# A change to a kernel

A Trainium2 kernel in raw Bass. Each change is traced through the code before it is run; then its result is given, and at the end why.

## The inputs

From the reference program:

~~~python
kernel_name = 'mk_hybrid_d2_jaxref_r8_49b8dd'
~~~

The reference program's inputs, by name, type and shape:

~~~text
L0_attn_a_x: float32 [4, 256, 256]
L0_attn_a_Wq: float32 [256, 256]
L0_attn_a_Wk: float32 [256, 256]
L0_attn_a_Wv: float32 [256, 256]
L0_attn_a_Wg: float32 [256, 256]
L0_attn_a_Wp: float32 [256, 256]
L0_attn_b_norm_scale: float32 [256]
L0_attn_b_conv_w: float32 [256, 1, 4]
L0_attn_b_conv_b: float32 [256]
L0_attn_b_in_proj_w: float32 [768, 256]
L0_attn_b_dt_bias: float32 [256]
L0_attn_b_head_mix: float32 [16, 16]
L0_attn_b_out_proj_w: float32 [256, 256]
L0_ffn_w_gate: float32 [256, 8]
L0_ffn_w1: float32 [8, 256, 512]
L0_ffn_w3: float32 [8, 256, 512]
L0_ffn_w2: float32 [8, 512, 256]
L1_attn_a_W_qkv: float32 [768, 256]
L1_attn_a_b_qkv: float32 [768]
L1_attn_a_W_out: float32 [256, 256]
L1_attn_a_b_out: float32 [256]
L1_attn_b_Wq: float32 [256, 2048]
L1_attn_b_Wk: float32 [256, 2048]
L1_attn_b_Wv: float32 [256, 2048]
L1_attn_b_Wa: float32 [256, 2048]
L1_attn_b_ba: float32 [2048]
L1_attn_b_Wb: float32 [256, 16]
L1_attn_b_bb: float32 [16]
L1_attn_b_Wg: float32 [256, 2048]
L1_attn_b_Wo: float32 [2048, 256]
L1_attn_b_qconv_w: float32 [2048, 4]
L1_attn_b_qconv_b: float32 [2048]
L1_attn_b_kconv_w: float32 [2048, 4]
L1_attn_b_kconv_b: float32 [2048]
L1_attn_b_vconv_w: float32 [2048, 4]
L1_attn_b_vconv_b: float32 [2048]
L1_attn_b_ln_g: float32 [128]
L1_attn_b_ln_b: float32 [128]
L1_ffn_w_ln1: float32 [256]
L1_ffn_wq: float32 [256, 256]
L1_ffn_bq: float32 [256]
L1_ffn_wk: float32 [256, 256]
L1_ffn_bk: float32 [256]
L1_ffn_wv: float32 [256, 256]
L1_ffn_bv: float32 [256]
L1_ffn_wo: float32 [256, 256]
L1_ffn_w_ln2: float32 [256]
L1_ffn_w_router: float32 [256, 8]
L1_ffn_w_gate_e: float32 [8, 256, 176]
L1_ffn_w_up_e: float32 [8, 256, 176]
L1_ffn_w_down_e: float32 [8, 176, 256]
L1_ffn_w_sh_gate: float32 [256, 704]
L1_ffn_w_sh_up: float32 [256, 704]
L1_ffn_w_sh_down: float32 [704, 256]
L1_ffn_w_sh_eg: float32 [256, 1]
~~~

## The kernel

This version passes the check below. Parts that the changes do not touch are left out, as marked.

~~~python
import numpy as np
import concourse.bass as bass
from concourse import mybir
from contextlib import ExitStack
FP32 = mybir.dt.float32
PART = mybir.dt.float32r
BF16 = mybir.dt.bfloat16
ALU = mybir.AluOpType
ACT = mybir.ActivationFunctionType
AX = mybir.AxisListType
P = 128
B, T, D = 4, 256, 256
# ... lines 13 to 15 left out
NB = 512
# ... lines 17 to 20 left out
class Chain:
    def __init__(self, engine, sem):
        self.engine, self.sem, self.count, self.base = engine, sem, 0, 0
    def then(self, instruction):
        self.count += 1
        instruction.then_inc(self.sem, 1)
        self.engine.wait_ge(self.sem, self.base + self.count)
class Core:
    def __init__(self, nc, ctx, args):
# ... lines 30 to 36 left out
        self.ident = sb("ident", [P, P])
        self.PS = ctx.enter_context(nc.psum_tensor("PS", [P, 8, NB], FP32))
# ... lines 39 to 41 left out
        self.core, self.nc, self.name = core, core.nc, name
# ... lines 43 to 57 left out
def setup(core):
    nc, s = core.nc, Stage(core, "setup")
    x_in, filled = s.sem("x_in"), s.sem("filled")
    with nc.Block() as block:
# ... lines 62 to 66 left out
        def _(pool):
            nc.gpsimd.memset(core.ident[:], 0.0).then_inc(filled, 1)
            pool.wait_ge(filled, 1)
            nc.gpsimd.affine_select(out=core.ident[:], in_=core.ident[:], compare_op=ALU.not_equal,
                                    fill=1.0, base=0, pattern=[[-1, P]],
# ... lines 72 to 83 left out
def norm(core, layer=True, rms_eps=None, weight=None):
    nc, X, XN, XT, PS = core.nc, core.X, core.XN, core.XT, core.PS
# ... lines 86 to 93 left out
    H = s.sb("H", [P, NT, D]) if rms_eps is not None else XN
    w_in, sumsq, rooted, scaled, turned, moved, chain_v = (s.sem(n) for n in (
        "w_in", "sumsq", "rooted", "scaled", "turned", "moved", "chain_v"))
    src = X if layer else XN
    with nc.Block() as block:
# ... lines 99 to 105 left out
        def _(dve):
            c = Chain(dve, chain_v)
# ... lines 108 to 127 left out
            else:
                c.then(last)
                c.then(nc.vector.tensor_tensor(rms[:], mv[:, :, 0], mv[:, :, 0], ALU.mult))
                nc.vector.tensor_tensor(rms[:], rms[:], mv[:, :, 1], ALU.add).then_inc(sumsq, 1)
# ... lines 132 to 163 left out
        def _(pe):
            pe.wait_ge(scaled, 1)
            for k in range(KD):
                for q in range(2):
                    for i in range(4):
                        last = nc.tensor.transpose(PS[:, 2 * k + q, i * P:(i + 1) * P],
                                                   H[:, 4 * q + i, k * P:(k + 1) * P], core.ident[:])
                    last.then_inc(turned, 1)
    s.end()
def linear_attention(core):
    nc, a, X, XT, PS = core.nc, core.a, core.X, core.XT, core.PS
# ... lines 175 to 185 left out
    with nc.Block() as block:
# ... lines 187 to 258 left out
        def _(pool):
            for b in range(B):
                pool.wait_ge(s_ev, b + 1)
                for j in range(2):
                    v = ST[:, b % 2, j, j * P:(j + 1) * P]
                    last = nc.gpsimd.affine_select(out=v, in_=v, compare_op=ALU.is_ge, fill=0.0, base=0,
# ... lines 265 to 267 left out
        def _(dve):
# ... lines 269 to 276 left out
            for i in range(NT):
                dve.wait_ge(y_mm, i + 1)
                nc.vector.tensor_tensor(X[:, i, :], PS[:, 4 + i % 4, 0:D], X[:, i, :],
                                        ALU.add).then_inc(y_ev, 1)
    s.end()
def top2(core, s, dve, c, p, weights, rank):
    nc = core.nc
    bc = lambda t: t[:].unsqueeze(2).broadcast_to([P, NT, E])
# ... lines 285 to 289 left out
    for r in range(2):
        c.then(nc.vector.tensor_reduce(m[:], src[:], AX.X, ALU.max))
        c.then(nc.vector.tensor_tensor(eq[:], src[:], bc(m), ALU.is_equal))
        c.then(nc.vector.tensor_tensor(eq[:], eq[:], rank[:].unsqueeze(1).broadcast_to([P, NT, E]), ALU.mult))
        c.then(nc.vector.tensor_reduce(m[:], eq[:], AX.X, ALU.max))
        c.then(nc.vector.tensor_tensor(oh[:, r], eq[:], bc(m), ALU.is_equal))
        if r == 0:
            c.then(nc.vector.scalar_tensor_tensor(rest[:], oh[:, 0], -2.0, src[:], ALU.mult, ALU.add))
            src = rest
    c.then(nc.vector.tensor_tensor(oh[:, 0], oh[:, 0], oh[:, 1], ALU.add))
    return nc.vector.tensor_tensor(weights, oh[:, 0], p[:], ALU.mult)
def moe(core, a="L0_ffn_"):
    nc, args, X, XT, PS = core.nc, core.a, core.X, core.XT, core.PS
    I = 512
# ... lines 304 to 326 left out
    g_in, r_mm, tanh_d, sub_d, exp_d, chain_v, route_d = (s.sem(n) for n in (
        "g_in", "r_mm", "tanh_d", "sub_d", "exp_d", "chain_v", "route_d"))
    w_in = [s.sem("w_in0"), s.sem("w_in1")]
    up_mm, silu_d, h_d, dn_mm, dn_d = (s.sem(n) for n in ("up_mm", "silu_d", "h_d", "dn_mm", "dn_d"))
    xh_d, xl_d, wh_d, wl_d, hh_d, hl_d = (s.sem(n) for n in ("xh_d", "xl_d", "wh_d", "wl_d", "hh_d", "hl_d"))
    G = NH * MI
    with nc.Block() as block:
# ... lines 334 to 350 left out
        def _(pe):
# ... lines 352 to 360 left out
            def expert(j, r, first):
                pe.wait_ge(wh_d, 2 * j + r + 1)
                pe.wait_ge(wl_d, 2 * j + r + 1)
                for n in range(NH):
                    for m in range(MI):
# ... lines 366 to 374 left out
                        last.then_inc(up_mm, 1)
# ... lines 376 to 393 left out
        def _(act):
# ... lines 395 to 409 left out
            def expert(j, r, first):
                for g in range(G):
                    act.wait_ge(up_mm, (2 * j + r) * G + g + 1)
# ... lines 413 to 450 left out
        def _(dve):
            c = Chain(dve, chain_v)
# ... lines 453 to 457 left out
            nc.vector.tensor_tensor(logit[:], logit[:], mx[:].unsqueeze(2).broadcast_to([P, NT, E]),
                                    ALU.subtract).then_inc(sub_d, 1)
            dve.wait_ge(exp_d, 1)
            c.then(nc.vector.tensor_reduce(mx[:], prob[:], AX.X, ALU.add))
            c.then(nc.vector.reciprocal(mx[:], mx[:]))
            c.then(nc.vector.tensor_tensor(prob[:], prob[:], mx[:].unsqueeze(2).broadcast_to([P, NT, E]), ALU.mult))
            c.then(top2(core, s, dve, c, prob, weight[:].rearrange("p e i -> p i e"), rank))
            def expert(j, r, first):
# ... lines 466 to 471 left out
                for i in range(NT):
                    dve.wait_ge(dn_mm, (2 * j + r) * NT + i + 1)
                    nc.vector.scalar_tensor_tensor(X[:, i, :], PS[:, 4 + i % 4, 0:D],
                                                   weight[:, bass.ds(2 * j + r, 1), i], X[:, i, :],
                                                   ALU.mult, ALU.add).then_inc(dn_d, 1)
# ... lines 477 to 482 left out
def conv_scan(core):
    nc, a, X, XN, XT, PS = core.nc, core.a, core.X, core.XN, core.XT, core.PS
# ... lines 485 to 488 left out
    C = T // CH
# ... lines 490 to 514 left out
    w_in, c_in, ready, conv_d, xc_d, mm, dt_ev, rot_v, rot_s, g_ev, sp1, dt_d, clip_d, exp_d, cexp, fin, mix_mm, mix_d, y_mm, y_ev, chain_v, chain_p, swap_d, res_d = (
        s.sem(n) for n in (
            "w_in", "c_in", "ready", "conv_d", "xc_d", "mm", "dt_ev", "rot_v", "rot_s", "g_ev", "sp1", "dt_d", "clip_d",
            "exp_d", "cexp", "fin", "mix_mm", "mix_d", "y_mm", "y_ev", "chain_v", "chain_p", "swap_d", "res_d"))
# ... lines 519 to 524 left out
    with nc.Block() as block:
# ... lines 526 to 539 left out
        def _(pool):
# ... lines 541 to 554 left out
            nc.gpsimd.tensor_tensor(X[:], X[:], XN[:], ALU.add).then_inc(res_d, 1)
        @block.vector
        def _(dve):
            c = Chain(dve, chain_v)
# ... lines 559 to 564 left out
            for tau in range(TAPS):
                for k in range(KD):
# ... lines 567 to 570 left out
                    else:
                        last = nc.vector.scalar_tensor_tensor(o, x, CW[:, k, tau:tau + 1], o, ALU.mult, ALU.add)
# ... lines 573 to 576 left out
            c.then(nc.vector.tensor_reduce(IM[:], core.ident[:].rearrange("p (h d) -> p d h", d=HD), AX.X, ALU.add))
            dve.wait_ge(w_in, 64)
            for k in range(KD):
                c.then(nc.vector.tensor_tensor(KM[:, k].rearrange("p (m d) -> p m d", d=HD),
                                               HM[:, k].unsqueeze(2).broadcast_to([P, HEADS, HD]),
                                               IM[:].unsqueeze(1).broadcast_to([P, HEADS, HD]), ALU.mult))
            trig = lambda q: TRIG[:, q].unsqueeze(1).broadcast_to([P, NB // T, T])
            two = lambda t: t.rearrange("p (b t) -> p b t", t=T)
            for g, (i, m, n) in enumerate(JOBS):
# ... lines 586 to 589 left out
                if i == 3:
# ... lines 591 to 594 left out
                    nc.vector.tensor_tensor(o, o, VS[:, r], ALU.add).then_inc(rot_s, 1)
            dve.wait_ge(sp1, 2)
            c.then(nc.vector.tensor_tensor(flat(DT), flat(A1), flat(A2), ALU.add))
            c.then(nc.vector.tensor_scalar(flat(DT), flat(DT), 1e-3, 2.0, ALU.max, ALU.min))
            c.then(nc.vector.tensor_tensor_scan(flat(A1), KEEP[:], flat(DT), 0.0, ALU.mult, ALU.add))
            c.then(nc.vector.tensor_scalar(flat(A1), flat(A1), 20.0, 0.0, ALU.min, ALU.max))
            nc.vector.tensor_tensor(chunks(A2), chunks(A1), chunks(A1)[:, :, 0:1].broadcast_to([P, ROWS * C, CH]),
# ... lines 602 to 606 left out
            c.then(nc.vector.tensor_tensor_scan(ck(0), KEEPC[:], ck(2), 0.0, ALU.mult, ALU.add))
            c.then(nc.vector.tensor_scalar(ck(0), ck(0), 80.0, 0.0, ALU.min, ALU.max))
            c.then(nc.vector.tensor_tensor(CK[:, 1], CK[:, 0], CK[:, 0, :, 0:1].broadcast_to([P, ROWS, C]), ALU.subtract))
# ... lines 610 to 612 left out
            c.then(nc.vector.tensor_tensor_scan(flat(CUM), KEEP[:], flat(VR), 0.0, ALU.mult, ALU.add))
# ... lines 614 to 619 left out
            c.then(nc.vector.tensor_tensor_scan(ck(7), KEEPC[:], ck(6), 0.0, ALU.mult, ALU.add))
            c.then(nc.vector.tensor_tensor(ck(7), ck(7), ck(4), ALU.mult))
            dve.wait_ge(exp_d, 3)
            c.then(nc.vector.tensor_tensor(chunks(A1), chunks(A1), ck(7).unsqueeze(2).broadcast_to([P, ROWS * C, CH]),
                                           ALU.mult))
            nc.vector.tensor_tensor(flat(VR), flat(VR), flat(A1), ALU.add).then_inc(fin, 1)
# ... lines 626 to 632 left out
            for i in range(NT):
                dve.wait_ge(y_mm, i + 1)
                nc.vector.tensor_tensor(X[:, i, :], PS[:, 4 + i % 4, 0:D], X[:, i, :],
                                        ALU.add).then_inc(y_ev, 1)
        @block.scalar
        def _(act):
# ... lines 639 to 643 left out
            for g, (i, m, n) in enumerate(JOBS[:TILES]):
                act.wait_ge(mm, g + 1)
                cols = slice(n * NB, (n + 1) * NB)
                nc.scalar.activation(A2[:, m, cols], PS[:, g % 4, :], ACT.Abs, bias=DB[:, m:m + 1])
                nc.scalar.activation(A1[:, m, cols], PS[:, g % 4, :], ACT.Relu, bias=DB[:, m:m + 1]).then_inc(dt_ev, 1)
# ... lines 649 to 701 left out
def softmax_attention(core, q, k, v, bq, bk, bv, wo, bo, rope, swapped, dst):
    nc, XT, PS = core.nc, core.XT, core.PS
# ... lines 704 to 726 left out
    w_in, b_in, consts, mm, ev, rot, km_d, v_mm, v_ev, s_mm, max_d, exp_d, t_mm, t_ev, o_mm, o_ev, ot_mm, ot_ev, y_mm, y_ev, chain_v, chain_p, swap_d, bo_d, rs_d = (
        s.sem(n) for n in (
            "w_in", "b_in", "consts", "mm", "ev", "rot", "km_d", "v_mm", "v_ev", "s_mm", "max_d", "exp_d", "t_mm", "t_ev",
            "o_mm", "o_ev", "ot_mm", "ot_ev", "y_mm", "y_ev", "chain_v", "chain_p", "swap_d", "bo_d", "rs_d"))
# ... lines 731 to 750 left out
    with nc.Block() as block:
        @block.sync
        def _(sp):
# ... lines 754 to 763 left out
            row = lambda t: t.rearrange("(o n) -> o n", o=1).broadcast_to([P, D])
# ... lines 765 to 770 left out
        def _(pool):
# ... lines 772 to 774 left out
            c.then(nc.gpsimd.tensor_copy(IB[:], core.ident[:]))
            c.then(nc.gpsimd.affine_select(out=LOW[:], in_=LOW[:], compare_op=ALU.is_ge, fill=-1e30, base=0,
# ... lines 777 to 787 left out
            if bo is not None:
                pool.wait_ge(b_in, B_IN)
                nc.gpsimd.tensor_tensor(dst[:], dst[:], BV[:, 1].unsqueeze(1).broadcast_to([P, NT, D]),
                                        ALU.add).then_inc(bo_d, 1)
# ... lines 792 to 798 left out
        def _(pe):
# ... lines 800 to 833 left out
            def turn(u):
# ... lines 835 to 837 left out
                for i in range(4):
                    last = nc.tensor.transpose(PS[:, 3 + u % 2, i * P:(i + 1) * P],
                                               PR[:, u % 4, i * P:(i + 1) * P], core.ident[:])
# ... lines 841 to 863 left out
            for kk in range(KD):
                for n in range(NH):
                    for i in range(4):
                        last = nc.tensor.transpose(PS[:, 2 * kk + n, i * P:(i + 1) * P],
                                                   ON[:, 4 * n + i].rearrange("p h d -> p (h d)")[:, kk * P:(kk + 1) * P],
                                                   core.ident[:])
# ... lines 870 to 902 left out
        def _(dve):
            c = Chain(dve, chain_v)
            c.then(nc.vector.tensor_reduce(HMASK[:], core.ident[:].rearrange("p (h d) -> p h d", d=HD), AX.X, ALU.add))
            nc.vector.tensor_scalar(HMASK[:], HMASK[:], float(HD) ** -0.5, None, ALU.mult).then_inc(km_d, 1)
            if rope is not None:
# ... lines 908 to 910 left out
                trig = lambda x: TRIG[:, x].unsqueeze(1).broadcast_to([P, NB // T, T])
                for g, (i, m, n, cp) in enumerate(JOBS):
                    dve.wait_ge(mm, g + 1)
                    o = QK[:, i, m, n * NB:(n + 1) * NB]
                    if cp == 0:
                        nc.vector.scalar_tensor_tensor(two(o), two(PS[:, g % 4, :]), BC[:, i, m:m + 1], trig(0),
                                                       ALU.add, ALU.mult).then_inc(ev, 1)
                    else:
                        r = g // 2 % 2
                        nc.vector.scalar_tensor_tensor(two(RS[:, r]), two(PS[:, g % 4, :]), BS[:, i, m:m + 1], trig(1),
                                                       ALU.add, ALU.mult).then_inc(ev, 1)
                        dve.wait_ge(ev, g + 1)
                        nc.vector.tensor_tensor(o, o, RS[:, r], ALU.add).then_inc(rot, 1)
            else:
                dve.wait_ge(b_in, B_IN)
            for i in range(NT):
                dve.wait_ge(v_mm, i + 1)
                nc.vector.tensor_tensor(V[:, i, :, 0:HD], PS[:, 4 + i % 4, 0:D].rearrange("p (h d) -> p h d", d=HD),
                                        BV[:, 0].rearrange("p (h d) -> p h d", d=HD), ALU.add).then_inc(v_ev, 1)
# ... lines 930 to 942 left out
            def normalise(i):
# ... lines 944 to 946 left out
                nc.vector.tensor_tensor(ON[:, i], o[:, :, 0:HD],
                                        REC[:, i % 2].unsqueeze(2).broadcast_to([P, HEADS, HD]),
# ... lines 949 to 970 left out
            for i in range(NT):
                dve.wait_ge(y_mm, i + 1)
                nc.vector.tensor_tensor(dst[:, i, :], PS[:, 4 + i % 4, 0:D], dst[:, i, :],
                                        ALU.add).then_inc(y_ev, 1)
    s.end()
def routed_ffn(core):
    nc, a, X, XN, XT, PS = core.nc, core.a, core.X, core.XN, core.XT, core.PS
    I, SH = 176, 704
# ... lines 979 to 1006 left out
    g_in, r_mm, log_d, sub_d, exp_d, chain_v, route_d, wt_mm, wt_d, wt_out, res_d = (s.sem(n) for n in (
        "g_in", "r_mm", "log_d", "sub_d", "exp_d", "chain_v", "route_d", "wt_mm", "wt_d", "wt_out", "res_d"))
# ... lines 1009 to 1013 left out
    up_mm, silu_d, su_d, h_d, dn_mm, yt_ev, y_mm = (s.sem(n) for n in (
        "up_mm", "silu_d", "su_d", "h_d", "dn_mm", "yt_ev", "y_mm"))
# ... lines 1016 to 1024 left out
    def arrived(engine, sems, count, m):
        if m in GROUPS:
            engine.wait_ge(sems[GROUPS.index(m)], count(GROUPS.index(m)))
# ... lines 1028 to 1040 left out
    with nc.Block() as block:
        @block.sync
        def _(sp):
# ... lines 1044 to 1053 left out
            sp.wait_ge(wt_d, 1)
# ... lines 1055 to 1057 left out
            for i in range(len(GROUPS) - 1):
                if i > 2:
                    load(i)
                for m, lo, hi, r in PIECES:
                    if GROUPS[i] <= m < GROUPS[i + 1]:
                        sp.dma_start(CB[lo:hi, m, :], scratch[r:r + 1].rearrange("o i p -> o (i p)")
                                     .broadcast_to([hi - lo, N])).then_inc(r_in[i], 16)
# ... lines 1065 to 1068 left out
        def _(pool):
# ... lines 1070 to 1084 left out
            nc.gpsimd.tensor_tensor(X[:], X[:], XN[:], ALU.add).then_inc(res_d, 1)
            tiles(pool, tile, 0)
        @block.tensor
        def _(pe):
# ... lines 1089 to 1095 left out
            nc.tensor.transpose(PS[0:NT * R, 6, 0:P], weight[:].rearrange("p i r -> p (i r)"),
                                core.ident[:]).then_inc(wt_mm, 1)
            pe.wait_ge(wt_d, 1)
            pe.wait_ge(xh_d, 1)
            pe.wait_ge(xl_d, 1)
            def up(m, r, first):
                pe.wait_ge(uh_d, m + 1)
                pe.wait_ge(ul_d, m + 1)
                for n in range(NH):
# ... lines 1105 to 1113 left out
                    last.then_inc(up_mm, 1)
# ... lines 1115 to 1137 left out
            for i in range(NT):
                pe.wait_ge(yt_ev, KD * (i // 4 + 1))
                for k in range(KD):
                    last = nc.tensor.transpose(PS[:, 4 + i // 2, (i % 2) * D + k * P:(i % 2) * D + (k + 1) * P],
                                               YT[:, k, i * P:(i + 1) * P], core.ident[:])
# ... lines 1143 to 1145 left out
        def _(act):
# ... lines 1147 to 1153 left out
            act.wait_ge(wt_mm, 1)
            nc.scalar.copy(WT[:], PS[0:NT * R, 6, 0:P]).then_inc(wt_d, 1)
            def up_weights(m, r):
                if isinstance(m, int):
                    arrived(act, w_in, lambda i: 16, m)
                    if m >= 2:
                        act.wait_ge(up_mm, NH * m - NH)
                else:
                    act.wait_ge(up_mm, NH * m - NH)
                nc.scalar.copy(UW[0][:, r], W[:, bass.ds(m, 1), 0:UP].rearrange("p o n -> p (o n)")).then_inc(uh_d, 1)
            def tile(m, r):
# ... lines 1165 to 1168 left out
                for n in range(NH):
                    act.wait_ge(up_mm, NH * m + n + 1)
# ... lines 1171 to 1190 left out
        def _(dve):
            c = Chain(dve, chain_v)
# ... lines 1193 to 1199 left out
            nc.vector.tensor_tensor(logit[:], logit[:], mx[:].unsqueeze(2).broadcast_to([P, NT, E]),
                                    ALU.subtract).then_inc(sub_d, 1)
            dve.wait_ge(exp_d, 1)
            c.then(nc.vector.tensor_reduce(mx[:], prob[:], AX.X, ALU.add))
            c.then(nc.vector.reciprocal(mx[:], mx[:]))
            c.then(nc.vector.tensor_tensor(prob[:], prob[:], mx[:].unsqueeze(2).broadcast_to([P, NT, E]), ALU.mult))
            top2(core, s, dve, c, prob, weight[:, :, 0:E], rank).then_inc(route_d, 1)
            def tile(m, r):
# ... lines 1208 to 1210 left out
                for n in range(NH):
                    cols = slice(n * NB, (n + 1) * NB)
                    dve.wait_ge(up_mm, NH * m + n + 1)
                    nc.vector.tensor_tensor(SU[:, n, :], PS[:, 5 + 2 * n, :], CB[:, bass.ds(m, 1), cols]
# ... lines 1215 to 1222 left out
            for i in range(NT):
                dve.wait_ge(y_mm, i // 2 + 1)
                nc.vector.tensor_tensor(X[:, i, :], PS[:, 4 + i // 2, (i % 2) * D:(i % 2 + 1) * D], X[:, i, :], ALU.add)
    s.end()
def delta_attention(core):
    nc, a, X, XN, XT, PS = core.nc, core.a, core.X, core.XN, core.XT, core.PS
    H, HD, TAPS = 16, 128, 4
    BT, OC, C = 64, 32, 8
    NBLK, NO, NI = T // BT, BT // OC, OC // C
    NC = NO * NI
    BH = H * B
    SB_ = 4
    NS = BH // SB_
    WIN = BT + TAPS - 1
    NW = BH * BT // NB
    NR = 4
    PAIRS = C * (C + 1) // 2
    tri = lambda s: sum(C - r for r in range(s))
# ... lines 1241 to 1243 left out
    KQ = sb("KQ", [P, 2, NO, BH, OC])
    V = sb("V", [P, BH, BT])
    A = sb("A", [P, BH, BT])
    S = sb("S", [P, BH, HD])
    F = sb("F", [P, BH, 2, OC])
    M = sb("M", [P, 2, 2, BH, PAIRS])
    DD = sb("DD", [P, BH, PAIRS])
    DC = sb("DC", [P, BH, C + 1])
    DF = sb("DF", [P, BH, C + 1])
    AJ = sb("AJ", [P, BH, NI])
    AO = sb("AO", [P, BH])
    PJ = sb("PJ", [P, BH])
    TR = sb("TR", [P, 3, NB])
# ... lines 1257 to 1265 left out
    DS = flat3(X[:]).rearrange("p (n j t) -> p n j t", n=BH, j=NI)
    GR = flat3(XN[:]).rearrange("p (o h w) -> p o h w", o=NO, h=H)
    W = flat3(XT[:]).rearrange("p (n t) -> p n t", n=BH)
    room = lambda r: M[:, r].rearrange("p q n w -> p (q n w)")
    WH = room(1)[:, 0:2048].rearrange("p (r i k n) -> p r i k n", r=2, i=4, k=KD)
    TMP = room(1)[:, 2048:2048 + 6 * B * BT].rearrange("p (r i b t) -> p r i b t", r=2, i=3, b=B)
    RT = room(0)[:, 0:BH * BT]
# ... lines 1273 to 1275 left out
    WO = F[:].rearrange("p n q t -> p (n q t)").rearrange("p (h n) -> p h n", h=H)
    GATE = lambda g: KQ[:, g // 4, 0].rearrange("p n t -> p (n t)")[:, (g % 4) * NB:(g % 4 + 1) * NB]
    VF, AF = (t[:].rearrange("p n t -> p (n t)") for t in (V, A))
    YB = TR[:, 0, :].rearrange("p (i d) -> p i d", i=2)
    spill = nc.dram_tensor(f"spill_{outer.tag}", (P, NT * D), FP32, kind="Internal").ap()
    ydram = nc.dram_tensor(f"y_{outer.tag}", (NBLK, 2, P, D), FP32, kind="Internal").ap()
    gdram = nc.dram_tensor(f"gram_{outer.tag}", (NO, NI, 2, H, B, PAIRS), FP32, kind="Internal").ap()
# ... lines 1283 to 1285 left out
    with nc.Block() as block:
        @block.sync
        def _(sp):
# ... lines 1289 to 1297 left out
            sp.dma_start(BB[:], a[pre + "bb"].rearrange("(o h) -> o h", o=1).broadcast_to([P, H])).then_inc(c_in, 16)
# ... lines 1299 to 1303 left out
        def _(pool):
# ... lines 1305 to 1308 left out
            nc.gpsimd.memset(DC[:], 1.0)
# ... lines 1310 to 1314 left out
            for o in range(T // OC):
                for k in range(KD):
                    last = nc.tensor.matmul(PS[:, 0, o * H:(o + 1) * H], XB[:, k, o], WB[:, k, :],
                                            start=(k == 0), stop=(k == KD - 1))
            last.then_inc(z_mm, 1)
        @block.scalar
        def _(act):
            act.wait_ge(bias_d, 1)
            nc.scalar.activation(NBETA[:], NBETA[:], ACT.Sigmoid).then_inc(beta_d, 1)
        @block.vector
        def _(dve):
            for k in range(KD):
                last = nc.vector.tensor_copy(XB[:, k].rearrange("p o (b t) -> p b o t", b=B),
                                             XT[:, k].rearrange("p (b o t) -> p b o t", b=B, t=OC))
            last.then_inc(perm_d, 1)
            for k in range(KD):
                nc.vector.tensor_copy(XP[:, k, :, TAPS - 1:], XT[:, k].rearrange("p (b t) -> p b t", b=B))
            nc.vector.tensor_scalar(CEN[:], core.ident[:], -1.0 / HD, None, ALU.add)
            dve.wait_ge(z_mm, 1)
            nc.vector.tensor_tensor(NBETA[:], PS[:, 0, 0:T // OC * H].rearrange("p (o h) -> p o h", h=H),
                                    BB[:].unsqueeze(1).broadcast_to([P, T // OC, H]), ALU.add).then_inc(bias_d, 1)
            dve.wait_ge(beta_d, 1)
            nc.vector.tensor_scalar(NBETA[:], NBETA[:], -1.0, None, ALU.mult)
    for sem in (c_in, z_mm, beta_d, bias_d, spilt, perm_d):
        nc.gpsimd.sem_clear(sem)
    nc.all_engine_barrier()
    def one_block(n):
# ... lines 1342 to 1358 stand in the diff
            @block.sync
            def _(sp):
                outs = a["L1_attn_b_outs"]
                for h in range(H):
                    if h >= 2:
                        sp.wait_ge(p_mm, 4 * (h - 1))
                    sp.dma_start(WH[:, h % 2].rearrange("p i k n -> p (i k n)"),
                                 a["L1_attn_b_heads"][h]).then_inc(wh_in[h % 2], 16)
                def scatter(o, jj):
                    for t in range(C):
                        at = jj * C + t
                        rows = GR[at::OC, o].rearrange("p h (q u) -> p q h u", q=2)
                        for q in range(2):
                            sp.dma_start(gdram[o, jj, q].rearrange("h b w -> b h w")[:, :, tri(t):tri(t) + C - t],
                                         rows[:, q, :, at:(jj + 1) * C],
                                         allow_slow_non_contiguous=True).then_inc(sc_out[o * NI + jj], 16)
                def spread(ci):
                    o, jj = ci // NI, ci % NI
                    sp.wait_ge(sc_out[ci], 16 * 2 * C)
                    if ci >= 2:
                        sp.wait_ge(q_d, ci - 1)
                    sp.dma_start(room(ci % 2), gdram[o, jj].rearrange("q h b w -> (q h b w)")
                                 .rearrange("(o n) -> o n", o=1).broadcast_to([P, 2 * BH * PAIRS])).then_inc(m_in[ci % 2], 16)
                sp.wait_ge(gr_d, 2)
                scatter(0, 0)
                sp.wait_ge(p_mm, 4 * H)
                sp.wait_ge(act_d, 3 * H)
                spread(0)
                scatter(0, 1)
                spread(1)
                scatter(0, 2)
                scatter(0, 3)
                sp.wait_ge(gr_d, 4)
                for ci in range(2, NC):
                    if ci < NI + 2:
                        scatter(1, ci - 2)
                    spread(ci)
                    if ci >= NI:
                        j = ci - NI
                        sp.wait_ge(rest_mm, NI - 1)
                        if j:
                            sp.wait_ge(gate_mm, 4 * j)
                        sp.dma_start(WG[:], outs[4 * j:4 * j + 4, :, 0:KD * P].rearrange("h p n -> p h n")).then_inc(wg_in, 16)
                sp.wait_ge(base_d, NC)
                sp.dma_start(WO, outs[:, :, KD * P:].rearrange("h p n -> p h n")).then_inc(wo_in, 16)
                sp.wait_ge(y_d, 2)
                sp.dma_start(ydram[bass.ds(n, 1)].rearrange("o i p d -> p (o i) d"), YB).then_inc(y_out, 16)
                sp.wait_ge(y_out, 16)
                for r in range(2):
                    sp.wait_ge(wh_in[r], 16 * H // 2)
                    sp.wait_ge(m_in[r], 16 * NC // 2)
                sp.wait_ge(wg_in, 64)
                sp.wait_ge(wo_in, 16)
            @block.gpsimd
            def _(pool):
                c = Chain(pool, chain_p)
                def decays(o):
                    av = A[:, :, o * OC:(o + 1) * OC].rearrange("p n (j t) -> p n j t", t=C)
                    if o:
                        pool.wait_ge(w_d, o * NI)
                        pool.wait_ge(sdec_d, o)
                    c.then(nc.gpsimd.memset(DS[:, :, :, C - 1:C], 1.0))
                    for t in reversed(range(C - 1)):
                        c.then(nc.gpsimd.tensor_tensor(DS[:, :, :, t], DS[:, :, :, t + 1], av[:, :, :, t + 1], ALU.mult))
                    c.then(nc.gpsimd.tensor_tensor(AJ[:], DS[:, :, :, 0], av[:, :, :, 0], ALU.mult))
                    c.then(nc.gpsimd.tensor_tensor(AO[:], AJ[:, :, 0], AJ[:, :, 1], ALU.mult))
                    for i in range(2, NI):
                        last = nc.gpsimd.tensor_tensor(AO[:], AO[:], AJ[:, :, i], ALU.mult)
                        if i < NI - 1:
                            c.then(last)
                    last.then_inc(ds_d, 1)
                def prepare(ci):
                    o, jj = ci // NI, ci % NI
# ... lines 1432 to 1435 left out
                    for t in range(C - 1, 0, -1):
                        last = nc.gpsimd.tensor_tensor(DD[:, :, tri(t - 1) + 1:tri(t)], DD[:, :, tri(t):tri(t + 1)],
                                                       step(t).broadcast_to([P, BH, C - t]), ALU.mult)
# ... lines 1439 to 1443 left out
                    q = M[:, ci % 2, 1]
                    if ci:
                        pool.wait_ge(base_d, ci)
                    c.then(nc.gpsimd.tensor_tensor(DC[:, :, 1:], DD[:, :, 0:C], step(0).broadcast_to([P, BH, C]), ALU.mult))
                    decay = DC
                    if jj:
# ... lines 1450 to 1453 left out
                        c.then(nc.gpsimd.tensor_tensor(DF[:], DC[:], p.unsqueeze(2).broadcast_to([P, BH, C + 1]), ALU.mult))
# ... lines 1455 to 1458 left out
                    cols = slice(jj * C, (jj + 1) * C)
                    for i in range(2):
                        c.then(nc.gpsimd.tensor_tensor(F[:, :, i, cols], F[:, :, i, cols], decay[:, :, i:i + C], ALU.mult))
                    nc.gpsimd.tensor_tensor(F[:, :, 0, cols], F[:, :, 0, cols], V[:, :, at:at + C], ALU.subtract).then_inc(fp_d, 1)
# ... lines 1463 to 1470 left out
                for ci in range(NC):
                    o, jj = ci // NI, ci % NI
                    if jj:
                        pool.wait_ge(wt_mm, NR * ci)
                        r = W[:, :, 0:jj * C]
                        nc.gpsimd.tensor_tensor(r, r, AJ[:, :, jj:jj + 1].broadcast_to([P, BH, jj * C]),
                                                ALU.mult).then_inc(wdec_d, 1)
                        pool.wait_ge(wdec_d, rests(o, jj))
                    if ci + 1 < NC:
                        prepare(ci + 1)
            @block.tensor
            def _(pe):
# ... lines 1483 to 1507 left out
                def state_t(o, g):
                    if g >= 2:
                        pe.wait_ge(st_da if g % 2 else st_dv, NS // 2 * o + g // 2)
                    for i in range(SB_):
                        last = nc.tensor.transpose(PS[:, 6 + g % 2, i * P:(i + 1) * P], S[:, SB_ * g + i, :], core.ident[:])
                    last.then_inc(st_mm, 1)
                def columns(o, g):
# ... lines 1515 to 1517 left out
                    for i in range(SB_):
                        last = nc.tensor.matmul(PS[:, 5 * (g % 2), i * 2 * OC:(i + 1) * 2 * OC].rearrange("p (q t) -> p q t", q=2),
                                                TR[:, g % 3, i * P:(i + 1) * P], KQ[:, :, o, SB_ * g + i, :], start=True, stop=True)
                    last.then_inc(f_mm, 1)
                def key_rows(o, r):
                    if r >= 2:
                        pe.wait_ge(kr_d, NR * o + r - 1)
                    for i in range(4):
                        h = 4 * r + i
                        last = nc.tensor.transpose(PS[:, 6 + r % 2, i * P:(i + 1) * P],
                                                   KQ[:, 0, o, B * h:B * (h + 1), :], core.ident[:])
                    last.then_inc(kt_mm, 1)
                def turn(ci, r):
                    if r >= 2:
                        pe.wait_ge(wt_d, NR * ci + r - 1)
                    for i in range(4):
                        h = 4 * r + i
                        last = nc.tensor.transpose(PS[:, 6 + r % 2, i * P:(i + 1) * P], W[:, B * h:B * (h + 1), :], core.ident[:])
                    last.then_inc(wt_mm, 1)
                def rest(o, jj):
                    ci = o * NI + jj
                    pe.wait_ge(base_d, ci)
                    for h in range(H):
                        if h % 4 == 0:
                            pe.wait_ge(wt_d, NR * (ci - 1) + h // 4 + 1)
                        for b in range(B):
                            rows = slice(OC * b, OC * b + jj * C)
                            last = nc.tensor.matmul(
                                PS[:, 1 + b, h * 2 * C:(h + 1) * 2 * C].rearrange("p (q t) -> p q t", q=2),
                                WT(o)[rows, h, :],
                                GR[rows, o, h].rearrange("p (q t) -> p q t", q=2)[:, :, jj * C:(jj + 1) * C],
                                start=True, stop=True)
                    last.then_inc(rest_mm, 1)
                def update(o, r):
                    pe.wait_ge(wt_d, NR * (NI * (o + 1) - 1) + r + 1)
                    if r == 0:
                        pe.wait_ge(base_d, NI * (o + 1))
                    else:
                        pe.wait_ge(sadd_d, NR * o + r)
                    for i in range(4):
                        h = 4 * r + i
                        for b in range(B):
                            rows = slice(OC * b, OC * (b + 1))
# ... lines 1561 to 1566 stand in the diff
                        pe.wait_ge(gate_d, h - 1)
                    for k in range(KD):
                        last = nc.tensor.matmul(PS[:, 6 + h % 2, 0:B * BT], WG[:, h % 4, k * P:(k + 1) * P],
                                                XP[:, k, :, bass.ds(n * BT + TAPS - 1, BT)],
                                                start=(k == 0), stop=(k == KD - 1))
                    last.then_inc(gate_mm, 1)
                for h in range(H):
                    head(h)
                pe.wait_ge(act_d, 3 * H)
                pe.wait_ge(raw_d, H)
                pe.wait_ge(k_d, H)
                gram(0)
                for g in range(NS + 1):
                    if g < NS:
                        state_t(0, g)
                    if g >= 1:
                        columns(0, g - 1)
                gram(1)
                for o in range(NO):
                    for r in range(NR):
                        if r == 0:
                            pe.wait_ge(f_d, NS * (o + 1))
                        key_rows(o, r)
                    pe.wait_ge(kr_d, NR * (o + 1))
                    for jj in range(NI):
                        ci = o * NI + jj
                        if o:
                            for h in range(4 * jj, 4 * jj + 4):
                                gate(h)
                            pe.wait_ge(gate_d, 4 * jj + 4)
                        pe.wait_ge(w_d, ci + 1)
                        if jj:
                            pe.wait_ge(wdec_d, rests(o, jj))
                        for r in range(NR):
# ... lines 1601 to 1609 stand in the diff
                                if r == 1:
                                    pe.wait_ge(q_d, NI * (o + 1))
                                    pe.wait_ge(o_d, NI * (o + 1))
                                for g in range(4 * r - 4, 4 * r):
                                    state_t(o + 1, g)
                                    if g >= 1:
# ... lines 1616 to 1622 stand in the diff
                        pe.wait_ge(o_d, NC)
                    if g >= 2:
                        pe.wait_ge(norm_d, g - 1)
                    nc.tensor.matmul(PS[:, 6 + g % 2, :], CEN[:], VF[:, g * NB:(g + 1) * NB], start=True,
                                     stop=True).then_inc(cen_mm, 1)
                def variance(g):
                    pe.wait_ge(sq_d, g + 1)
                    if g >= 2:
                        pe.wait_ge(var_d, g - 1)
                    nc.tensor.matmul(PS[:, 5 * (g % 2), :], ONES[:], AF[:, g * NB:(g + 1) * NB], start=True,
                                     stop=True).then_inc(var_mm, 1)
                def project(h):
                    pe.wait_ge(out_d, h // 2 + 1)
                    if h == 0:
                        pe.wait_ge(wo_in, 16)
                        pe.wait_ge(sadd_d, NR * NO)
                    for i in range(2):
                        last = nc.tensor.matmul(PS[:, 1 + i, 0:D], VF[:, h * B * BT + i * P:h * B * BT + (i + 1) * P],
                                                WO[:, h, :], start=(h == 0), stop=(h == H - 1))
                    last.then_inc(yo_mm, 1)
                for g in range(NW + 2):
                    if g < NW:
                        centre(g)
                    if 1 <= g < NW + 1:
                        variance(g - 1)
                    if g >= 2:
                        project(2 * (g - 2))
                        project(2 * (g - 2) + 1)
            @block.scalar
            def _(act):
# ... lines 1653 to 1679 left out
                def state_copy(o, g):
# ... lines 1681 to 1683 left out
                    nc.scalar.copy(TR[:, g % 3, :], PS[:, 6 + g % 2, :]).then_inc(st_da, 1)
                def f_copy(o, g):
                    act.wait_ge(f_mm, NS * o + g + 1)
                    nc.scalar.copy(F[:, SB_ * g:SB_ * (g + 1)].rearrange("p n q t -> p (n q t)"),
# ... lines 1688 to 1694 left out
                def key_rows(o, r):
                    act.wait_ge(kt_mm, NR * o + r + 1)
# ... lines 1697 to 1701 left out
                def turn(ci, r):
                    act.wait_ge(wt_mm, NR * ci + r + 1)
                    nc.scalar.copy(WT(ci // NI)[:, 4 * r:4 * r + 4, :].rearrange("p h v -> p (h v)"),
                                   PS[:, 6 + r % 2, :]).then_inc(wt_d, 1)
                cuts = [0, 0, 21, 42, BH]
                states(0)
                for o in range(NO):
                    for r in range(NR):
                        key_rows(o, r)
                    act.wait_ge(ds_d, o + 1)
                    for jj in range(NI):
                        ci = o * NI + jj
# ... lines 1714 to 1720 left out
                        if jj == NI - 1:
                            last.then_inc(sdec_d, 1)
                        for r in range(NR):
                            turn(ci, r)
                        act.wait_ge(q_d, ci + 1)
                        nc.scalar.copy(V[:, :, o * OC + jj * C:o * OC + (jj + 1) * C],
                                       PS[:, 5, :].rearrange("p (n t) -> p n t", t=C)).then_inc(o_d, 1)
                    if o + 1 < NO:
                        states(o + 1)
                def square(g):
                    act.wait_ge(cen_mm, g + 1)
                    if g == 0:
                        act.wait_ge(fp_d, NC)
# ... lines 1734 to 1743 left out
                act.wait_ge(yo_mm, H)
                for i in range(2):
                    nc.scalar.copy(YB[:, i], PS[:, 1 + i, 0:D]).then_inc(y_d, 1)
            @block.vector
            def _(dve):
                c = Chain(dve, chain_v)
                def head(h):
                    r = h % 2
                    win = lambda bank: PS[:, bank, 0:B * WIN].rearrange("p (b t) -> p b t", b=B)
                    for tau in range(TAPS - 1):
                        for i in range(3):
                            if tau == 0:
                                dve.wait_ge(tap0, 3 * h + i + 1)
                            else:
                                dve.wait_ge(tap_c, 6 * h + 3 * (tau - 1) + i + 1)
                            nc.vector.scalar_tensor_tensor(TMP[:, r, i], win(4 * r + i)[:, :, tau:tau + BT],
                                                           CW[:, i, h, tau:tau + 1], TMP[:, r, i], ALU.mult,
                                                           ALU.add).then_inc(conv_d if tau == TAPS - 2 else tap_c, 1)
                def gram_rows(o, i):
                    dve.wait_ge(gr_mm, 2 * o + i + 1)
                    beta = NBETA[:, bass.ds(NO * n + o, 1), 8 * i:8 * i + 8].rearrange("p o h -> p (o h)")
                    nc.vector.tensor_tensor(GR[:, o, 8 * i:8 * i + 8], PS[:, 1 + 2 * o + i, :].rearrange("p (h w) -> p h w", h=8),
                                            beta.unsqueeze(2).broadcast_to([P, 8, 2 * OC]), ALU.mult).then_inc(gr_d, 1)
                def state_copy(o, g):
                    dve.wait_ge(st_mm, NS * o + g + 1)
                    if g >= 3:
# ... lines 1770 to 1784 stand in the diff
                    k = M[:, ci % 2, 0]
                    nc.vector.tensor_tensor(k[:, :, 1:], k[:, :, 1:], DD[:, :, 0:PAIRS - 1], ALU.mult).then_inc(mk_d, 1)
                def chunk(o, jj):
                    ci = o * NI + jj
                    k, q = M[:, ci % 2, 0], M[:, ci % 2, 1]
                    key_decays(ci)
# ... lines 1791 to 1832 stand in the diff
                gram_rows(0, 1)
                for g in range(0, NS, 2):
                    state_copy(0, g)
                gram_rows(1, 0)
                gram_rows(1, 1)
                for o in range(NO):
                    for jj in range(NI):
                        chunk(o, jj)
                    dve.wait_ge(sdec_d, o + 1)
                    for r in range(NR + 1):
                        if r < NR:
                            dve.wait_ge(up_mm, NR * o + r + 1)
                            x = S[:, 16 * r:16 * (r + 1), :].rearrange("p (h b) k -> p b h k", b=B)
                            nc.vector.tensor_tensor(x, x, PS[:, 1:1 + B, :].rearrange("p b (h k) -> p b h k", k=HD),
                                                    ALU.add).then_inc(sadd_d, 1)
                        if o + 1 < NO and r >= 1:
                            state_copy(o + 1, 4 * r - 4)
                            state_copy(o + 1, 4 * r - 2)
                for g in range(NW):
                    x = slice(g * NB, (g + 1) * NB)
                    dve.wait_ge(var_d, g + 1)
                    c.then(nc.vector.reciprocal(RT[:, x], RT[:, x]))
                    nc.vector.scalar_tensor_tensor(VF[:, x], PS[:, 6 + g % 2, :], LN[:, 0:1], RT[:, x], ALU.mult,
                                                   ALU.mult).then_inc(norm_d, 1)
                    dve.wait_ge(norm_d, g + 1)
                    if g == 0:
                        dve.wait_ge(gate_d, H)
                    nc.vector.scalar_tensor_tensor(VF[:, x], VF[:, x], LN[:, 1:2], GATE(g), ALU.add,
# ... lines 1861 to 1868 left out
    with nc.Block() as block:
# ... lines 1870 to 1879 left out
        def _(dve):
            dve.wait_ge(x_in, 16)
            dve.wait_ge(y_in, 16 * NBLK)
            nc.vector.tensor_tensor(X[:], X[:], XN[:], ALU.add).then_inc(sum_d, 1)
# ... lines 1884 to 1887 left out
        core = Core(nc, ctx, args)
# ... lines 1889 to 1919 left out
def trig_table(base, head=16):
    inv = (np.float32(1.0) / np.float32(base) ** (np.arange(0, head, 2, dtype=np.float32) / np.float32(head)))
# ... lines 1922 to 1963 left out
~~~

## The check

Each version is built for the chip and then run in the instruction-level simulator with its race detector on. The run must end, and the outputs must be finite and agree with the reference within bounds. A version can fail by a data race, a semaphore race, a deadlock, NaN or inf, wrong values, a read of memory that it has not written, or a refusal by the build. The simulator fills memory that was never written with NaN and refuses most reads of bytes that still belong to an earlier tile.

## Change 1, to the kernel above

~~~diff
--- before.py
+++ after.py
@@ -1342,17 +1342,18 @@
         s = Stage(core, "block")
         names = ["p_mm", "tap0", "tap_c", "conv_d", "act_d", "raw_d", "a_d", "k_d", "gr_mm", "gr_d",
                  "st_mm", "st_dv", "st_da", "f_mm", "f_d", "ds_d", "dd_d", "mk_d", "mq_d", "fp_d", "wdec_d", "kt_mm", "kr_d",
-                 "w_d", "base_d", "q_d", "o_d", "wt_mm", "wt_d", "rest_mm", "up_mm", "sdec_d", "sadd_d",
+                 "w_d", "base_d", "q_d", "tq_d", "o_d", "wt_mm", "wt_d", "rest_mm", "up_mm", "sdec_d", "sadd_d",
                  "gate_mm", "gate_d", "cen_mm", "sq_d", "var_mm", "var_d", "norm_d", "out_d", "yo_mm", "y_d", "y_out",
                  "wg_in", "wo_in", "chain_v", "chain_p"]
         (p_mm, tap0, tap_c, conv_d, act_d, raw_d, a_d, k_d, gr_mm, gr_d,
          st_mm, st_dv, st_da, f_mm, f_d, ds_d, dd_d, mk_d, mq_d, fp_d, wdec_d, kt_mm, kr_d,
-         w_d, base_d, q_d, o_d, wt_mm, wt_d, rest_mm, up_mm, sdec_d, sadd_d,
+         w_d, base_d, q_d, tq_d, o_d, wt_mm, wt_d, rest_mm, up_mm, sdec_d, sadd_d,
          gate_mm, gate_d, cen_mm, sq_d, var_mm, var_d, norm_d, out_d, yo_mm, y_d, y_out,
          wg_in, wo_in, chain_v, chain_p) = (s.sem(x) for x in names)
         wh_in = [s.sem("wh_in0"), s.sem("wh_in1")]
         m_in = [s.sem("m_in0"), s.sem("m_in1")]
         sc_out = [s.sem(f"sc_out{j}") for j in range(NC)]
+        QB = TR[:, 1, :].rearrange("p (n t) -> p n t", t=C)
         by_b = lambda t: t.rearrange("p (h b) w -> p b h w", b=B)
         rests = lambda o, jj: (NI - 1) * o + jj
         with nc.Block() as block:
@@ -1561,6 +1562,22 @@
                             last = nc.tensor.matmul(PS[:, 1 + b, i * P:(i + 1) * P], WT(o)[rows, h, :], KR(o)[rows, h, :],
                                                     start=True, stop=True)
                     last.then_inc(up_mm, 1)
+                def queries(ci):
+                    o, jj = ci // NI, ci % NI
+                    out = PS[:, 5, :].rearrange("p (n t) -> p n t", t=C)
+                    q = M[:, ci % 2, 1]
+                    if ci:
+                        pe.wait_ge(o_d, ci)
+                    pe.wait_ge(fp_d, ci + 1)
+                    nc.tensor.matmul(out, core.ident[:], F[:, :, 1, jj * C:(jj + 1) * C], start=True, stop=False)
+                    if jj:
+                        pe.wait_ge(base_d, ci + 1)
+                        nc.tensor.matmul(out, core.ident[:], QB, start=False, stop=False)
+                    for t in range(C):
+                        pe.wait_ge(tq_d, C * ci + t + 1)
+                        last = nc.tensor.matmul(out[:, :, t:], core.ident[:], q[:, :, tri(t):tri(t + 1)],
+                                                start=False, stop=(t == C - 1))
+                    last.then_inc(q_d, 1)
                 def gate(h):
                     pe.wait_ge(wg_in, 16 * (h // 4 + 1))
                     if h >= 2:
@@ -1601,9 +1618,12 @@
                             turn(ci, r)
                         if jj + 1 < NI:
                             rest(o, jj + 1)
+                            queries(ci)
+                    update(o, 0)
+                    queries(NI * o + NI - 1)
                     if o + 1 < NO:
                         for r in range(NR + 1):
-                            if r < NR:
+                            if 0 < r < NR:
                                 update(o, r)
                             if r >= 1:
                                 pe.wait_ge(sadd_d, NR * o + r)
@@ -1616,7 +1636,7 @@
                                         columns(o + 1, g - 1)
                         columns(o + 1, NS - 1)
                     else:
-                        for r in range(NR):
+                        for r in range(1, NR):
                             update(o, r)
                 def centre(g):
                     if g == 0:
@@ -1770,15 +1790,15 @@
                         dve.wait_ge(f_mm, NS * o + g - 2)
                     nc.vector.tensor_copy(TR[:, g % 3, :], PS[:, 6 + g % 2, :]).then_inc(st_dv, 1)
                 lanes = lambda t: t.rearrange("p (n t) -> p n t", t=C)
-                FK, FQ = lanes(PS[:, 0, :]), lanes(PS[:, 5, :])
+                FK = lanes(PS[:, 0, :])
                 group = lambda q: PS[:, 1:1 + B, 0:2 * C * H].rearrange("p b (h q t) -> p b h q t", q=2, t=C)[:, :, :, q, :]
-                part = lambda r, w: TR[:, r, 0:BH * w].rearrange("p (n w) -> p n w", w=w)
-                def base(o, jj, q, out):
+                part = lambda w: TR[:, 0, 0:BH * w].rearrange("p (n w) -> p n w", w=w)
+                def base(o, jj):
                     cols = slice(jj * C, (jj + 1) * C)
                     if jj == 0:
-                        return nc.vector.tensor_copy(out, F[:, :, q, cols])
-                    c.then(nc.vector.tensor_tensor(by_b(out), group(q), by_b(DC[:, :, q:q + C]), ALU.mult))
-                    return nc.vector.tensor_tensor(out, out, F[:, :, q, cols], ALU.add)
+                        return nc.vector.tensor_copy(FK, F[:, :, 0, cols])
+                    c.then(nc.vector.tensor_tensor(by_b(FK), group(0), by_b(DC[:, :, 0:C]), ALU.mult))
+                    return nc.vector.tensor_tensor(FK, FK, F[:, :, 0, cols], ALU.add)
                 def key_decays(ci):
                     dve.wait_ge(dd_d, ci + 1)
                     dve.wait_ge(m_in[ci % 2], 16 * (ci // 2 + 1))
@@ -1791,42 +1811,28 @@
                     dve.wait_ge(fp_d, ci + 1)
                     if jj:
                         dve.wait_ge(rest_mm, rests(o, jj))
-                    c.then(base(o, jj, 0, FK))
+                    c.then(base(o, jj))
                     dve.wait_ge(mk_d, ci + 1)
                     for t in range(C - 1):
                         w = C - 1 - t
-                        c.then(nc.vector.tensor_tensor(part(0, w), k[:, :, tri(t) + 1:tri(t + 1)],
+                        c.then(nc.vector.tensor_tensor(part(w), k[:, :, tri(t) + 1:tri(t + 1)],
                                                        FK[:, :, t:t + 1].broadcast_to([P, BH, w]), ALU.mult))
-                        c.then(nc.vector.tensor_tensor(FK[:, :, t + 1:], FK[:, :, t + 1:], part(0, w), ALU.add))
+                        c.then(nc.vector.tensor_tensor(FK[:, :, t + 1:], FK[:, :, t + 1:], part(w), ALU.add))
                     dve.wait_ge(ds_d, o + 1)
                     if ci:
                         dve.wait_ge(wt_mm, NR * ci)
                     nc.vector.tensor_tensor(W[:, :, jj * C:(jj + 1) * C], FK, DS[:, :, jj, :], ALU.mult).then_inc(w_d, 1)
                     if ci:
-                        dve.wait_ge(o_d, ci)
-                    last = base(o, jj, 1, FQ)
-                    last.then_inc(base_d, 1)
+                        dve.wait_ge(q_d, ci)
+                    if jj:
+                        nc.vector.tensor_tensor(by_b(QB), group(1), by_b(DC[:, :, 1:]), ALU.mult).then_inc(base_d, 1)
+                    else:
+                        nc.vector.memset(QB[:, 0:1, 0:1], 0.0).then_inc(base_d, 1)
                     dve.wait_ge(mq_d, ci + 1)
-                    start = c.count
-                    for t in range(C + 1):
-                        if t < C:
-                            if t >= 3:
-                                dve.wait_ge(chain_v, start + 2 * t - 3)
-                            nc.vector.tensor_tensor(part(t % 3, C - t), q[:, :, tri(t):tri(t + 1)],
-                                                    FK[:, :, t:t + 1].broadcast_to([P, BH, C - t]), ALU.mult).then_inc(chain_v, 1)
-                        if t:
-                            u = t - 1
-                            if u == 0:
-                                dve.wait_ge(base_d, ci + 1)
-                            dve.wait_ge(chain_v, start + 2 * u + 1)
-                            last = nc.vector.tensor_tensor(FQ[:, :, u:], FQ[:, :, u:], part(u % 3, C - u), ALU.add)
-                            if u < C - 1:
-                                last.then_inc(chain_v, 1)
-                            else:
-                                last.then_inc(q_d, 1)
-                    c.count = start + 2 * C - 1
-                    dve.wait_ge(chain_v, c.count)
-                    dve.wait_ge(q_d, ci + 1)
+                    for t in range(C):
+                        x = q[:, :, tri(t):tri(t + 1)]
+                        nc.vector.tensor_tensor(x, x, FK[:, :, t:t + 1].broadcast_to([P, BH, C - t]), ALU.mult).then_inc(tq_d, 1)
+                    dve.wait_ge(tq_d, C * (ci + 1))
                 for h in range(H):
                     head(h)
                 gram_rows(0, 0)
~~~

### Trace

1. Hunks in order.
- Semaphores: `tq_d` is added to `names` and to the unpacking at the same place, after `q_d`. `QB` becomes a view of `TR[:, 1, :]`, [P, 64, 8].
- PE: `queries(ci)` is added. It accumulates into bank 5 from `F[:, :, 1, cols]`, `QB` and `M[:, ci % 2, 1]`. It waits on `o_d`, `fp_d`, `base_d`, `tq_d` and increments `q_d`.
- PE loop: `queries(ci)` follows `rest(o, jj + 1)`. `update(o, 0)` and `queries(NI * o + NI - 1)` follow the jj loop, and `update(o, 0)` leaves the r loops.
- DVE helpers: `FQ` goes, `part` is fixed to `TR[:, 0]`, and `base` only fills `FK`.
- DVE chunk: `base_d` now comes from the `QB` product or a one-element memset. The q products go in place into `M` and increment `tq_d`. The chain bookkeeping goes, and so do the DVE waits on `o_d` and on `q_d` ci+1.

2. Shapes and operands. NI = 4, NO = 2, NC = 8, C = 8, BH = 64. The first matmul moves 64 x 8 = 512 columns into one 2 KiB bank, which is the limit. At t = 3, `out[:, :, 3:]` is 64 x 5 and `q[:, :, tri(3):tri(4)]` is 21:26, also 5 wide. At t = 7 the slice is 35:36 and the output is one wide. Operands are in SBUF and the output is in PSUM, both legal for PE.

3. Accumulation in bank 5. Does the group keep its bits? The start=True matmul covers all 512 columns on all partitions, so every later start=False matmul adds. The Trainium skill (PSUM page) says a second `first_mm` in the bank would break this. Between start and stop PE issues only this group, and its matmuls complete in program order. The sum is F*decay + group(1)*DC[1:] + the products q*FK, the same terms that `FQ` held. The values agree.

4. Bank 5 against ACT. ACT copies `PS[:, 5, :]` after `q_d` ci+1 and increments `o_d`. `queries(1)` waits `o_d` 1 and `queries(7)` waits `o_d` 7. For o = 1, `columns` comes after `pe.wait_ge(q_d, NI * (o + 1))` and `pe.wait_ge(o_d, NI * (o + 1))`, both at 4. `queries(3)` is issued before those waits, so they can be met.

5. Deadlock question. Trip ci = 0: PE waits `w_d` 1, turns, then `rest(0,1)` waits `base_d` 1. DVE gives that from the memset with no q_d wait, since ci = 0. `queries(0)` then needs `tq_d` 1..8, given by DVE without help from PE. Middle trip ci = 2: `rest(0,3)` needs `base_d` 3, and DVE first needs `q_d` 2, from `queries(1)`, already issued in trip 1. Last trip ci = 7: `update(1,0)` needs `base_d` 8, behind `q_d` 7 from `queries(6)`, issued in trip 6. `queries(7)` needs `tq_d` 64 and `o_d` 7, and ACT's turns for ci = 7 come before its wait on `q_d` 8. No cycle shows in the printed lines.

6. `QB` reuse. Can DVE overwrite `QB` while PE reads it? The write at ci follows `dve.wait_ge(q_d, ci)`, raised by the last matmul of `queries(ci - 1)`. The write at ci = 1 also follows the ci = 0 memset on the same DVE. DVE waits `rest_mm` 1, and that `rest` waited `base_d` 1, so the memset has completed. At the o boundary, the state copies into TR slot 1 wait `st_mm`, incremented by transposes that PE issues after `queries(3)`. PE's reads are therefore finished.

7. `M` reuse. `spread(2)` waits `q_d` 1, now raised after PE's last read of `M[:, 0, 1]`. The key reads precede `tq_d` 8, which PE waited on. The in-place product reads and writes identical addresses, and each t has its own slice. `dve.wait_ge(tq_d, C * (ci + 1))` holds back the next `FK` write until the products have read bank 0.

8. `DC` and banks 1 to 4. Pool rewrites `DC` after `base_d`, which follows the `group(1)` product. At jj = 0 the base reads no `DC`. `rest` and `update(o, 0)` also wait on `base_d` before writing banks 1 to 4, and DVE's reads are over by then.

9. `F`, second half. Who may overwrite it now that PE is the reader? The read is `F[:, :, 1, jj * C:(jj + 1) * C]` in `queries(ci)`. For o = 0, the next writer is ACT's `f_copy` after `f_mm`, from `columns(1, g)`, issued behind `queries(3)`, so that pair is ordered. For o = 1 there is another writer: `WO = F[:]...` covers all 4096 elements (16 x 256) of `F`, and SP does `sp.wait_ge(base_d, NC)` followed by `sp.dma_start(WO, outs[:, :, KD * P:]...)`.

10. Following that pair. Previously `base_d` was incremented by `base(o, jj, 1, FQ)`, whose final instruction read `F[:, :, 1, cols]`, so `base_d` = 8 meant the last F read was finished. Now the eighth increment comes from `tensor_tensor(by_b(QB), group(1), ...)`, which does not read `F`. The remaining reader is the first matmul of `queries(7)`, on `F[:, :, 1, 24:32]`. PE reaches it after `update(1, 0)`, which itself has `pe.wait_ge(base_d, NI * (o + 1))` = 8. So DMA and matmul are both released by the same `base_d` 8, and the matmul stands behind sixteen heads' share of that update (4 heads x 4 b).

11. Could another SP wait order them? Before the DMA, SP passes `spread(7)` with `q_d` 6, `rest_mm` 3 and `gate_mm` 12. `q_d` 6 is `queries(5)`, and `gate_mm` 12 comes before trip jj = 3. None reaches `q_d` 8. PE waits `wo_in` only in `project(0)`, after `queries(7)`, which protects the weights' reader and not this read. The edge is absent on every schedule.
Correction to step 10: the update is 16 matmuls, 4 heads by 4 batches, not sixteen heads.

12. Remaining places. `update(o, 1)` still waits `sadd_d` NR*o+1, and DVE gives it after `up_mm`. `YB` uses TR slot 0 at the tail, far from `QB`. `RT` covers `M[:, 0]`, last read in `queries(6)`; the tail's matmuls follow it on PE. `variance` uses banks 0 and 5, and `centre` has `o_d` NC before it.

13. Weighing. Numerics, `QB`, `M`, bank 5 and the wait cycle all hold. The one fault is the DMA of `WO` into `F` against PE's read of `F` in `queries(7)`, with no ordering in either direction. It may also spoil values, depending on when the DMA lands, but the unordered pair exists on every schedule and the detector should meet it first. The forecast is a data race on `F`.

Verdict before the run: it fails with a data race (chance of passing: 4 in 100).

### Result

The version failed with a data race.

~~~text
RaceCondition: Single-core race (core 0)
READ(F_delta17) without proper synchronization with prior op WRITE(F_delta17) that updates stage_sem46 to 16, but this READ only waited on stage_sem46 >= 0. The prior op is SDMA packets on HWDGE queue of SP (qSPDynamicHW) engines 0,1,2,3,4,5,6,7,8,9,10,11,12,13,14,15 (#291 on engine 0).
Prior Instruction I-9427 :  SP DMACopy wait:S[stage_sem24]>=8 out=[dt.float32@F_delta17_set:[[4096, 128], [256, 16], [1, 256]]] in=[dt.float32@in_L1_attn_b_outs_set+256:[[512, 128], [65536, 16], [1, 256]]] queue=qSPDynamicHW mode=Copy oob_is_err=True cce_op=AluOpType.bypass single_packet=False ant_dge_precooked=True  update:S[stage_sem46]+=16
Current Instruction I-11361 :  PE Matmult wait:S[stage_sem19]>=8 out=[dt.float32@PS_set+2560:[[4096, 128], [1, 512]]] in=[dt.float32@F_delta17_set+56:[[4096, 128], [64, 64], [1, 8]], dt.float32@ident_set:[[128, 128], [1, 128]]] start_tensor_calc=True stop_tensor_calc=False tile_size=(128, 128) tile_position=(0, 0) 
~~~

## Trying a fix

Steps 9 to 11 found it. `stage_sem46` is `wo_in`; I-9427 is the `WO` load, released by `stage_sem24` = `base_d` at 8. I-11361 reads `F` from offset 56, the second half's columns 24:32, in `queries(7)`. The load must additionally wait for `q_d` 8.

~~~diff
--- before.py
+++ after.py
@@ -1402,4 +1402,5 @@
                         sp.dma_start(WG[:], outs[4 * j:4 * j + 4, :, 0:KD * P].rearrange("h p n -> p h n")).then_inc(wg_in, 16)
                 sp.wait_ge(base_d, NC)
+                sp.wait_ge(q_d, NC)
                 sp.dma_start(WO, outs[:, :, KD * P:].rearrange("h p n -> p h n")).then_inc(wo_in, 16)
                 sp.wait_ge(y_d, 2)
~~~

The last matmul of `queries(7)` raises `q_d` to 8, after its read of `F`, so the load into `WO` now follows that read. Nothing leading to `q_d` 8 waits for `wo_in`: PE asks for it only in `project(0)`, later in its own order. No cycle should arise. The remaining risk is a second fault hidden so far in `M`, bank 5 or left-out ACT and Pool lines; the printed orderings there hold. Chance of passing: 88 in 100.

The patched version passed the check.

The run confirms that the load of `WO` now follows the first matmul of `queries(7)` and that no second fault stops this version; the patched version was not run on a chip. The patch cures the fault. It gives up the overlap of that load with the work between `base_d` 8 and `q_d` 8: `update(1, 0)`, DVE's last in-place q products and `queries(7)`. The kept `sp.wait_ge(base_d, NC)` adds no order, since PE passes `base_d` 8 before it raises `q_d` to 8.

## Why change 1 failed

A wait before an overwrite must count an increment raised after the last read. Until the change the eighth `base_d` sat on the DVE instruction that read `F[:, :, q, cols]` for q = 1, so `sp.wait_ge(base_d, NC)` protected `F`. The eighth `q_d` now takes that role, because the Trainium skill's TensorE page says that matmuls complete in program order.

A chip would be exposed too: by the skill's DMA page, a DMA is held back only by the waits of its issuing sequencer, and SP had no wait that follows the read, so the matmul could take projection weights as query terms. That outcome is not run.

The trace in hindsight. The forecast was right, by the real cause. Step 9 decided it by asking who overwrites `F` once PE reads it; steps 10 and 11 followed `base_d` 8 to both sides and found the other SP waits too early.

Step 10's "sixteen heads' share of that update" was false, as step 11 corrected. Step 12's "`RT` covers `M[:, 0]`" is false: `RT` takes BH*BT = 4096 of the 2*64*36 = 4608 elements there; the ordering argument stands. The writer of `RT` that comes before DVE's reciprocal is in left-out lines, so step 12 could not check it.

The pass of the patched version supports the closings on deadlock, `QB`, `M`, bank 5 and the values.

To carry over. When a change moves a buffer's last read to another instruction, on the same engine or another, check every wait that releases an overwrite of that buffer, aliases such as `WO` on `F` included: the overwrite must now be ordered after the new read, directly or through other waits, and not only after the old one.
